# A change to a kernel

A Trainium2 kernel in raw Bass. Each change is traced through the code before it is run; then its result is given, and at the end why.

## The inputs

From the reference program:

~~~python
kernel_name = 'mk_seq_preln_d2_jaxref_r8_4b84d8'
~~~

The reference program's inputs, by name, type and shape:

~~~text
L0_attn_in_features: float32 [16, 256, 128]
L0_attn_Wq: float32 [128, 128]
L0_attn_Wk: float32 [128, 128]
L0_attn_Wv: float32 [128, 128]
L0_attn_Wo: float32 [128, 128]
L0_ffn_router_w: float32 [128, 8]
L0_ffn_router_b: float32 [8]
L0_ffn_w1: float32 [8, 128, 512]
L0_ffn_b1: float32 [8, 512]
L0_ffn_w2: float32 [8, 512, 128]
L0_ffn_b2: float32 [8, 128]
L1_attn_wq: float32 [64, 128]
L1_attn_wk: float32 [64, 128]
L1_attn_wv: float32 [64, 128]
L1_attn_wo: float32 [128, 64]
L1_ffn_w_gate: float32 [128, 8]
L1_ffn_b_gate: float32 [8]
L1_ffn_W1: float32 [8, 128, 512]
L1_ffn_b1: float32 [8, 512]
L1_ffn_W2: float32 [8, 512, 128]
L1_ffn_b2: float32 [8, 128]
~~~

## The kernel

This version passes the check below. Parts that the changes do not touch are left out, as marked.

~~~python
import concourse.bass as bass
from concourse import mybir
from concourse.alu_op_type import AluOpType as ALU
from contextlib import ExitStack
F32 = mybir.dt.float32
BF16 = mybir.dt.bfloat16
I32 = mybir.dt.int32
ACT = mybir.ActivationFunctionType
AX = mybir.AxisListType
P = 128
NSEQ, S, D = 16, 256, 128
TPS = S // P
NT = NSEQ * TPS
H, DH = 16, 8
NQ = H // 4
EPS = 1e-5
NPART = 3
# ... lines 18 to 20 left out
def counts(value):
    return not isinstance(value, int) or value > 0
def value(eng, v):
    return v if isinstance(v, int) else eng.to_reg(v)
def load_inputs(nc, t, dram):
    with ExitStack() as ctx:
        loaded = ctx.enter_context(nc.semaphore("loaded"))
        iota_base = ctx.enter_context(nc.semaphore("iota_base"))
        zeroed = ctx.enter_context(nc.semaphore("zeroed"))
# ... lines 30 to 32 left out
        def _(sp):
            n = 0
            for half in range(2):
                tiles = slice(half * NT // 2, (half + 1) * NT // 2)
                sp.dma_start(t["x"][:, tiles, :], dram["x"].rearrange("(t p) d -> p t d", p=P)[:, tiles, :]).then_inc(x_loaded[half], 16)
            for name in ("wq0", "wk0", "wv0", "wo0", "wr0", "wr1", "wq1", "wkv1", "wo1", "cst", "tri", "ids"):
                sp.dma_start(t[name][:], dram[name]).then_inc(loaded, 16)
                n += 1
            for name in ("br0", "br1"):
                sp.dma_start(t[name][:], dram[name].to_broadcast([P, E])).then_inc(loaded, 16)
                n += 1
            for name in ("b2r0", "b2r1"):
                sp.dma_start(t[name][:].rearrange("p e d -> p (e d)"), dram[name].to_broadcast([P, E * D])).then_inc(loaded, 16)
                n += 1
            sp.wait_ge(loaded, 16 * n)
            sp.dma_start(t["wpack0"][:], dram["wpack0"]).then_inc(t["packs_loaded"], 16)
# ... lines 49 to 66 left out
        def _(dve):
# ... lines 68 to 78 left out
            nc.vector.tensor_copy(t["before"][:], t["tri"][:, 0:P])
            nc.vector.tensor_copy(t["onesb"][:], t["tri"][:, P:2 * P])
def norm_scales(nc, t):
    with ExitStack() as ctx:
# ... lines 83 to 89 left out
        def _(dve):
# ... lines 91 to 98 left out
            nc.vector.scalar_tensor_tensor(out=tmp[:, 3, :], in0=tmp[:, 1, :], scalar=1.0 / D, in1=tmp[:, 2, :],
                                           op0=ALU.mult, op1=ALU.add).then_inc(var_ready, 1)
            dve.wait_ge(std_ready, 1)
            nc.vector.reciprocal(rstd[:], tmp[:, 4, :])
        @block.scalar
        def _(act):
            act.wait_ge(var_ready, 1)
            nc.scalar.activation(tmp[:, 4, :], tmp[:, 3, :], ACT.Sqrt, bias=t["eps"][:]).then_inc(std_ready, 1)
# ... lines 107 to 112 stand in the diff
        def sb(name, shape, dt):
            return ctx.enter_context(nc.sbuf_tensor(name, shape, dt))
# ... lines 115 to 121 stand in the diff
        mres = sb("mres", [P, TPS, H], F32)
        mpad = sb("mpad", [P, TPS, P], BF16)
        mparts = mpad[:, :, 0:NPART * H].rearrange("p s (a h) -> p s a h", h=H)
        mT = sb("mT", [NPART * H, S], BF16)
        pT = [sb(f"pT{u}", [P, 3 * 512], F32) for u in range(NQ)]
        oT = [sb(f"oT{i}", [P, NQ, S], F32) for i in range(2)]
        rcp = sb("rcp", [P, TPS, H], F32)
        on = sb("on", [P, TPS, D], F32)
        onT = sb("onT", [D, S], F32)
        qst, kst, vaug = t["qst"], t["kst"], t["vaug"]
        ident, identb = t["ident"], t["identb"]
        max_ps = ctx.enter_context(nc.psum_tensor("max_ps", [P, 2, 512], F32))
        sc_ps = ctx.enter_context(nc.psum_tensor("sc_ps", [P, 3, 512], F32))
        av_ps = ctx.enter_context(nc.psum_tensor("av_ps", [P, 512], F32))
        mix_ps = ctx.enter_context(nc.psum_tensor("mix_ps", [P, 2, 512], F32))
        xn_ready, xnT_done, xnT_ready = sem("xn_ready"), sem("xnT_done"), sem("xnT_ready")
        qk_done, part1_ready, resid_ready = sem("qk_done"), sem("part1_ready"), sem("resid_ready")
        part2_ready, parts_ready = sem("part2_ready"), sem("parts_ready")
        parts_stored = [sem(f"parts_stored{i}") for i in range(2)]
        stack_loaded = [sem(f"stack_loaded{i}") for i in range(NB)]
# ... lines 142 to 145 left out
        mT_done, mT_ready, mrows_loaded = sem("mT_done"), sem("mT_ready"), sem("mrows_loaded")
        v_done, v_ready = sem("v_done"), sem("v_ready")
        scores_done, probs_ready, av_done, oT_ready = sem("scores_done"), sem("probs_ready"), sem("av_done"), sem("oT_ready")
        o_done, rcp_ready, on_ready = sem("o_done"), sem("rcp_ready"), sem("on_ready")
        onT_done, onT_ready, out_done, x_added = sem("onT_done"), sem("onT_ready"), sem("out_done"), sem("x_added")
        stats_done = sem("stats_done")
        def unit_heads(k):
            return (0, 4 * k, 4) if k < 4 else (1, 2 * (k - 4), 2)
        block = ctx.enter_context(nc.Block())
# ... lines 155 to 164 stand in the diff
        @block.tensor
        def _(pe):
            def transpose_x(c, r, reduced):
                pe.wait_ge(xn_ready, c + 1)
                if reduced is not None:
                    pe.wait_ge(unit_reduced, reduced)
                elif c > 0:
                    pe.wait_ge(xnT_ready, c)
                for s in range(TPS):
                    last = nc.tensor.transpose(max_ps[:, 0, s * P:(s + 1) * P], xn[:, s, :], ident[:])
                last.then_inc(xnT_done, 1)
            def project_qk(c, r, reduced):
                pe.wait_ge(xnT_ready, c + 1)
                if reduced is not None:
# ... lines 179 to 186 stand in the diff
                    pe.wait_ge(v_ready, c)
# ... lines 188 to 194 stand in the diff
                if k == 0:
                    pe.wait_ge(stack_loaded[r], transfers(c, r, NB, LD))
                    if counts(c):
                        pe.wait_ge(mT_ready, c)
                if k in (0, 2):
                    pe.wait_ge(xnT_ready, projected)
                if k in (1, 3):
                    pe.wait_ge(resid_ready, projected)
                if counts(c * NU + k - 1):
                    pe.wait_ge(unit_reduced, c * NU + k - 1)
                s, h0, n = unit_heads(k)
                keys = P * (s + 1)
                bank = max_ps[:, k % 2, :].rearrange("p (h k) -> p h k", k=keys)
                nc.tensor.matmul(bank[:, :, keys - P:keys], identb[:], t["mask_qk"][:, 0:n, :],
                                 start=True, stop=False, skip_group_check=True)
                for j in range(n):
                    last = nc.tensor.matmul(bank[:, j, :], qst[r][0:KS, h0 + j, s * P:(s + 1) * P],
                                            kst[r][0:KS, h0 + j, 0:keys], start=False, stop=True, skip_group_check=True)
                last.then_inc(unit_done, 1)
            def transpose_max(c):
                pe.wait_ge(mparts_ready, c + 1)
                out = max_ps[:, 0, :].bitcast(BF16)
# ... lines 217 to 219 left out
            def scores(c, r, u):
                if u == 0:
                    pe.wait_ge(stack_loaded[r], transfers(c, r, NB, LD))
                    pe.wait_ge(mrows_loaded, (c + 1) * 16)
                if counts(c * NQ + u):
                    pe.wait_ge(probs_ready, c * NQ + u)
                for bk in range(3):
                    keys = slice(0, P) if bk < 2 else slice(P, S)
                    if bk < 2:
                        diag = sc_ps[:, bk, :].rearrange("p (h q) -> p h q", q=S)[:, :, 0:P]
                        nc.tensor.matmul(diag, identb[:], t["mask_kq"][:, 0:2, :], start=True, stop=False, skip_group_check=True)
                        for n in range(2):
                            h = 4 * u + 2 * bk + n
                            last = nc.tensor.matmul(sc_ps[:, bk, n * S:(n + 1) * S], kst[r][0:KM, h, keys],
                                                    qst[r][0:KM, h, :], start=False, stop=True, skip_group_check=True)
                    else:
                        nc.tensor.matmul(sc_ps[:, 2, :].rearrange("p (h q) -> p h q", q=P), identb[:], t["mask_kq"][:],
                                         start=True, stop=False, skip_group_check=True)
                        for n in range(4):
                            last = nc.tensor.matmul(sc_ps[:, 2, n * P:(n + 1) * P], kst[r][0:KM, 4 * u + n, keys],
                                                    qst[r][0:KM, 4 * u + n, P:S], start=False, stop=True, skip_group_check=True)
                last.then_inc(scores_done, 1)
            def values(c, r, heads):
                for h in heads:
                    u, j = h // 4, h % 4
                    if j == 0:
                        if u == 0:
                            pe.wait_ge(v_ready, c + 1)
                        pe.wait_ge(probs_ready, c * NQ + u + 1)
# ... lines 249 to 251 left out
                    col = (u % 2) * S
                    rows = slice(32 * j, 32 * j + 32)
                    nc.tensor.matmul(av_ps[rows, col:col + S], vaug[r % 2][:, 0, h, :], pT[u][:, j * S:(j + 1) * S],
                                     start=True, stop=False, tile_position=(0, 32 * j))
                    last = nc.tensor.matmul(av_ps[rows, col + P:col + S], vaug[r % 2][:, 1, h, :],
                                            pT[u][:, 4 * S + j * P:4 * S + (j + 1) * P], start=False, stop=True,
# ... lines 258 to 260 left out
            def transpose_o(c, r):
# ... lines 262 to 266 left out
                for s in range(TPS):
                    for u in range(NQ):
                        last = nc.tensor.transpose(mix_ps[:, s, u * P:(u + 1) * P], oT[r % 2][:, u, s * P:(s + 1) * P], ident[:])
                last.then_inc(o_done, 1)
            def t_v(c):
                return c + 2 if not isinstance(c, int) else min(c + 2, NSEQ)
            def transpose_on(c):
                pe.wait_ge(on_ready, c + 1)
                for s in range(TPS):
                    last = nc.tensor.transpose(mix_ps[:, 0, s * P:(s + 1) * P], on[:, s, :], ident[:])
                last.then_inc(onT_done, 1)
            def project_out(c):
                pe.wait_ge(onT_ready, c + 1)
                for s in range(TPS):
                    last = nc.tensor.matmul(mix_ps[:, 0, S + s * P:S + (s + 1) * P], onT[:, s * P:(s + 1) * P],
# ... lines 282 to 301 stand in the diff
                    values(b - 1, before, range(14, 15))
                next_units(0)
                if s4:
# ... lines 305 to 314 stand in the diff
                scores(b, r, 1)
                values(b, r, range(0, 2))
                next_units(3)
                values(b, r, range(2, 4))
                next_units(4)
                scores(b, r, 2)
                next_units(5)
                values(b, r, range(4, 6))
                next_units(6)
                values(b, r, range(6, 8))
                next_units(7)
                scores(b, r, 3)
                if s4:
                    transpose_on(b - 1)
                next_units(8, 9)
                values(b, r, range(8, 10))
                next_units(10, 11)
                values(b, r, range(10, 12))
                if s2:
                    project_v(b + 1, after, b)
                if s4:
                    project_out(b - 1)
# ... lines 337 to 339 left out
                transpose_on(b)
                project_out(b)
            run(pe, body, prologue, tail)
        @block.scalar
# ... lines 344 to 354 stand in the diff
                    act.wait_ge(parts_stored[1 - r % 2], transfers(c - 1, 1 - r % 2, 2, WR))
                nc.scalar.copy(parts[:, :, 0, :], max_ps[:, 1, :].rearrange("p (w s) -> p w s", w=2)).then_inc(part1_ready, 1)
            def copy_mT(c, r):
                act.wait_ge(mT_done, c + 1)
                if counts(c * 16):
# ... lines 360 to 367 stand in the diff
                if counts((c - 1) * NQ + u + 1):
                    act.wait_ge(av_done, (c - 1) * NQ + u + 1)
                nc.scalar.activation(pT[u][:], sc_ps[:].rearrange("p a s -> p (a s)"), ACT.Exp,
                                     scale=float(DH) ** -0.5).then_inc(probs_ready, 1)
            def copy_onT(c):
                act.wait_ge(onT_done, c + 1)
                if counts(c):
# ... lines 375 to 390 stand in the diff
                if s4:
                    copy_onT(b - 1)
                if s2:
                    copy_mT(b + 1, (r + 1) % NB)
            def tail(b, r):
                copy_onT(b)
            run(act, body, prologue, tail)
        @block.vector
        def _(dve):
            def normalise(c):
                if counts(c):
                    dve.wait_ge(xnT_done, c)
                for s in range(TPS):
                    i = c * TPS + s
                    last = nc.vector.tensor_scalar(xn[:, s, :], x[:, bass.ds(i, 1), :].rearrange("p a d -> p (a d)"),
                                                   mean[:, bass.ds(i, 1)], rstd[:, bass.ds(i, 1)], ALU.subtract, ALU.mult)
                last.then_inc(xn_ready, 1)
            def residual(c):
                dve.wait_ge(part1_ready, c + 1)
                if counts(c):
                    dve.wait_ge(parts_ready, c)
                nc.vector.tensor_tensor(resid[:], max_ps[:, 1, :].rearrange("p (w s) -> p w s", w=2), parts[:, :, 0, :],
                                        ALU.subtract).then_inc(resid_ready, 1)
                dve.wait_ge(resid_ready, c + 1)
                nc.vector.tensor_copy(parts[:, :, 1, :], resid[:]).then_inc(part2_ready, 1)
            def take_v(c, r):
                dve.wait_ge(v_done, c + 1)
                if counts(NQ * (c - 1)):
                    dve.wait_ge(av_done, NQ * (c - 1))
                nc.vector.tensor_copy(vaug[r % 2][:, :, :, 0:DH].rearrange("p s h d -> p (s h) d"),
                                      mix_ps[:, 1, 0:S].rearrange("p (g d) -> p g d", d=DH)).then_inc(v_ready, 1)
            def reduce_unit(c, k):
                dve.wait_ge(unit_done, c * NU + k + 1)
# ... lines 424 to 429 left out
                nc.vector.reduce_max(mx[:, s, h0:h0 + n], max_ps[:, k % 2, :].rearrange("p (h k) -> p h k", h=n),
                                     axis=AX.X).then_inc(unit_reduced, 1)
            def split_max(c):
                dve.wait_ge(unit_reduced, NU * (c + 1))
# ... lines 434 to 438 left out
                                               op0=ALU.mult, op1=ALU.subtract).then_inc(msplit, 1)
                dve.wait_ge(msplit, 3 * c + 2)
                nc.vector.tensor_copy(mparts[:, :, 1, :], mres[:]).then_inc(msplit, 1)
                dve.wait_ge(msplit, 3 * c + 3)
# ... lines 443 to 449 stand in the diff
            def normalise_o(c):
                dve.wait_ge(o_done, c + 1)
                o = mix_ps[:].rearrange("p s (h r) -> p s h r", r=32)
                if counts(c):
# ... lines 454 to 460 left out
            def add_x(c):
                dve.wait_ge(out_done, c + 1)
                xs = x[:, bass.ds(c * TPS, TPS), :].rearrange("p s d -> p (s d)")
                nc.vector.tensor_tensor(xs, mix_ps[:, 0, S:2 * S], xs, ALU.add).then_inc(x_added, 1)
                dve.wait_ge(x_added, c + 1)
                for s in range(TPS):
                    last = nc.vector.bn_stats(t["stats"][:, bass.ds(c * TPS + s, 1), :], x[:, bass.ds(c * TPS + s, 1), :])
# ... lines 468 to 474 stand in the diff
                for k in range(NU):
                    reduce_unit(0, k)
                split_max(0)
            def body(b, r, s1=True, s2=True, s4=True):
                def next_units(*ks):
                    if s2:
# ... lines 481 to 492 stand in the diff
                take_oT(b, r, 0)
                next_units(7, 8, 9, 10, 11)
                if s2:
                    split_max(b + 1)
                    take_v(b + 1, (r + 1) % NB)
                if s4:
                    add_x(b - 1)
# ... lines 500 to 503 left out
            run(dve, body, prologue, tail)
        @block.gpsimd
        def _(pool):
            def other_parts(c):
                pool.wait_ge(part2_ready, c + 1)
# ... lines 509 to 519 stand in the diff
            def store_parts(c, r):
                p = r % 2
                ready, readers = value(sp, c + 1), value(sp, transfers(c - 2, (r - 2) % NB, NB, LD))
                sp.wait_ge(parts_ready, ready)
                if counts(readers):
                    sp.wait_ge(stack_loaded[(r - 2) % NB], readers)
                sp.dma_start(scratch[p].rearrange("w a d h s -> (d h) (w a) s"), parts[:].rearrange("p w a s -> p (w a) s")
                             ).then_inc(parts_stored[p], 16)
            def load_stack(c, r):
                p = r % 2
                stored, read = value(sp, transfers(c, p, 2, WR)), value(sp, NQ * (c - 3))
                sp.wait_ge(parts_stored[p], stored)
                if counts(read):
                    sp.wait_ge(scores_done, read)
                for i in range(NPART):
                    rows = slice(NPART * i * DH, NPART * (i + 1) * DH)
                    sp.dma_start(kst[r][rows, :, :], scratch[p][1].rearrange("a d h s -> (a d) (h s)")).then_inc(stack_loaded[r], 16)
                for i in range(NPART):
                    for a in range(NPART):
                        rows = slice((NPART * i + a) * DH, (NPART * i + a + 1) * DH)
                        sp.dma_start(qst[r][rows, :, :], scratch[p][0, i].rearrange("d h s -> d (h s)")).then_inc(stack_loaded[r], 16)
            cleared = t["queue"].rearrange("(c p r) d -> c p (r d)", c=NSEQ, p=P)
            def clear_queue(c):
                sp.dma_start(cleared[bass.ds(c, 1), :, :].rearrange("a p f -> p (a f)"), t["nothing"][:]).then_inc(t["queue_cleared"], 16)
            def prologue():
                for c in range(2):
                    store_parts(c, c)
                    load_stack(c, c)
            def body(b, r, s1=True, s2=True, s4=True):
                if s1:
                    store_parts(b + 2, (r + 2) % NB)
                    load_stack(b + 2, (r + 2) % NB)
                clear_queue(b)
            run(sp, body, prologue, lambda b, r: None)
E, FF = 8, 512
FC = FF // P
RT = 2 * P
PK = 2 * FF + FC
NOWHERE = 1 << 20
GT = 8
# ... lines 560 to 563 left out
def route(nc, t, slots, w):
# ... lines 565 to 572 left out
    with ExitStack() as ctx:
        def sb(name, shape, dt):
            return ctx.enter_context(nc.sbuf_tensor(f"{name}_{w}", shape, dt))
        def ps(name, shape):
            return ctx.enter_context(nc.psum_tensor(f"{name}_{w}", shape, F32))
        def sem(name):
            return ctx.enter_context(nc.semaphore(name))
        xr = [sb(f"xr{i}", [P, GT, slots, D + 1], F32) for i in range(NG)]
        xrT = [sb(f"xrT{i}", [P, GH * P], F32) for i in range(2)]
        seats = sb("seats", [P, slots, NT], mybir.dt.uint32)
        lg = sb("lg", [P, NT, E], F32)
        cand, l2 = sb("cand", [P, GT, E], F32), sb("l2", [P, GT, E], F32)
        top, cmax = sb("top", [P, 2, NT], F32), sb("cmax", [P, GT], F32)
        gtmp, gexp = sb("gtmp", [P, 3, NT], F32), sb("gexp", [P, NT, E], F32)
        pick = sb("pick", [P, J + 1, E], BF16)
        place, posf = sb("place", [P, J, E], F32), sb("posf", [P, J], F32)
        filled = sb("filled", [P, E], F32)
        tcmp, tl, ends = sb("tcmp", [P, E, 16], F32), sb("tl", [P, E], F32), sb("ends", [P, E], F32)
        past, here = sb("past", [P, NTL, E], F32), sb("here", [P, NTL, E], F32)
        ef, first, row, left = sb("ef", [P, NTL], F32), sb("first", [P, NTL], F32), sb("row", [P, NTL], F32), sb("left", [P, NTL], F32)
        padf = sb("padf", [P, NTL, 2], F32)
# ... lines 594 to 604 left out
        def _(dve):
# ... lines 606 to 610 left out
            def normalise(g):
                par = g
                nc.vector.tensor_copy(xr[par][:, :, :, D:D + 1].bitcast(I32).rearrange("p t k a -> p t (k a)"),
                                      t["ids"][:, g * GT:(g + 1) * GT, 0:slots])
                for k in range(GT):
                    i = g * GT + k
                    nc.vector.tensor_scalar(xr[par][:, k, 0, 0:D], x[:, i, :], mean[:, i:i + 1], rstd[:, i:i + 1],
                                            ALU.subtract, ALU.mult).then_inc(xr_ready, 1)
# ... lines 619 to 649 left out
            dve.wait_ge(t["queue_cleared"], 16 * NSEQ)
# ... lines 651 to 654 left out
            normalise(0)
            normalise(1)
            for g in range(NG):
                choose(g)
                seat(g)
                if g + 2 < NG:
                    normalise(g + 2)
# ... lines 662 to 696 left out
        def _(act):
            for g in range(NG):
                for h in range(2):
# ... lines 700 to 703 left out
                    nc.scalar.copy(xrT[h][:], xT_ps[h][:]).then_inc(xT_ready, 1)
                if slots == 2:
                    act.wait_ge(xr_ready, GT * (g + 1))
                    nc.scalar.copy(xr[g][:, :, 1, 0:D], xr[g][:, :, 0, 0:D]).then_inc(both_ready, 1)
# ... lines 708 to 713 left out
        def _(pe):
            def logits(g):
                for h in range(2):
# ... lines 717 to 720 left out
                    for k in range(GH):
                        last = nc.tensor.transpose(xT_ps[h][:, k * P:(k + 1) * P], xr[g][:, h * GH + k, 0, 0:D], t["ident"][:])
# ... lines 723 to 731 left out
            def rank(g):
# ... lines 733 to 736 left out
                nc.tensor.matmul(rank_ps[:].rearrange("p j e -> p (j e)"), t["before"][:], pick[:].rearrange("p j e -> p (j e)"),
# ... lines 738 to 749 left out
        def _(pool):
            pool.wait_ge(t["queue_cleared"], 16 * NSEQ)
# ... lines 752 to 762 left out
def experts(nc, t, slots, w, ys):
    NTL, pads, tidx, queue = n_tiles(slots), t["pads"], t["tidx"], t["queue"]
    ident, wpack = t["ident"], t[f"wpack{w}"]
    with ExitStack() as ctx:
        def sb(name, shape, n=2, dt=F32):
            return [ctx.enter_context(nc.sbuf_tensor(f"{name}{i}_{w}", shape, dt)) for i in range(n)]
        def ps(name, shape):
            return ctx.enter_context(nc.psum_tensor(f"{name}_{w}", shape, F32))
        def sem(name):
            return ctx.enter_context(nc.semaphore(name))
        xt, xT, hT, yt = sb("xt", [P, 2, D + 1], 4), sb("xT", [P, RT]), sb("hT", [P, FC, RT]), sb("yt", [P, 2, D])
        b2r = t[f"b2r{w}"]
        w1, w2 = sb("w1b", [P, FF + FC]), sb("w2b", [P, FF])
        go = sb("go", [P, 2], 4, I32)
# ... lines 777 to 785 left out
        def run(eng, body):
            for i in range(4):
                body(i, i)
            with eng.Fori(1, (NTL - 3) // 4) as i:
                for r in range(4):
                    body(i * 4 + r, r)
            for i in range(NTL - 3, NTL + 2):
                body(i, i % 4)
        def has(i):
            return not isinstance(i, int) or 0 <= i < NTL
# ... lines 796 to 798 left out
        def _(pool):
            last_place = pool.to_reg(slots * NT * P - 1)
            def scatter(i, par, r):
                ready = value(pool, i + 1)
# ... lines 803 to 809 left out
            def body(i, r):
                if has(i - 2):
                    scatter(i - 2, r % 2, (r + 2) % 4)
            run(pool, body)
# ... lines 814 to 816 left out
        def _(sp):
            def load(i, r):
                row = sp.value_load(tidx[0:1, 1, bass.ds(i, 1)], min_val=0, max_val=E * CAP - RT)
                free = value(sp, i - 3)
                if counts(free):
                    sp.wait_ge(xT_done, free)
                    sp.wait_ge(go_ready, free)
                sp.dma_start(xt[r][:].rearrange("p s d -> p (s d)"),
# ... lines 825 to 827 left out
            def body(i, r):
                if has(i + 3):
                    load(i + 3, (r + 3) % 4)
            run(sp, body)
        @block.vector
        def _(dve):
            def expert(i):
                return nc.vector.value_load(tidx[0:1, 0, bass.ds(i, 1)], min_val=0, max_val=E - 1)
            def take_go(i, r):
                dve.wait_ge(xt_loaded[r], gathered(i, r))
                if not isinstance(i, int) or i >= 4:
                    dve.wait_ge(y_stored[r % 2], (i - 2 - r % 2) * 16)
                nc.vector.tensor_tensor(go[r][:].unsqueeze(2), xt[r][:, :, D:D + 1].bitcast(I32), pads[:, bass.ds(i * 2, 2)].unsqueeze(2),
# ... lines 841 to 858 left out
            def take_y(i, par):
                e = expert(i)
                dve.wait_ge(y_done, i + 1)
                if not isinstance(i, int) or i >= 2:
                    dve.wait_ge(y_stored[par], (i - par) * 16)
                bias = b2r[:, bass.ds(e, 1), :].to_broadcast([P, 2, D])
                nc.vector.tensor_tensor(yt[par][:], y_ps[par][:, 0:RT].rearrange("p (s d) -> p s d", d=D), bias,
# ... lines 866 to 869 left out
            def body(i, r):
                par = r % 2
                if has(i + 1):
                    copy_w1(i + 1, 1 - par)
                    take_xT(i + 1, 1 - par)
                if has(i - 1):
                    take_go(i - 1, (r - 1) % 4)
                if has(i - 2):
                    take_y(i - 2, par)
                if has(i):
                    copy_w2(i, par)
            run(dve, body)
        @block.scalar
        def _(act):
# ... lines 884 to 891 left out
            def body(i, r):
                par = r % 2
                if has(i):
                    relu(i, par)
            run(act, body)
        @block.tensor
        def _(pe):
            def transpose_in(i, r):
# ... lines 900 to 902 left out
                for s in range(2):
                    last = nc.tensor.transpose(xT_ps[:, s * P:(s + 1) * P], xt[r][:, s, 0:D], ident[:])
# ... lines 905 to 914 left out
            def second(i, par):
# ... lines 916 to 919 left out
                for s in range(2):
                    for c in range(FC):
                        last = nc.tensor.matmul(y_ps[par][:, s * D:(s + 1) * D], hT[par][:, c, s * P:(s + 1) * P],
                                                w2[par][:, c * D:(c + 1) * D], start=(c == 0), stop=(c == FC - 1))
                last.then_inc(y_done, 1)
            transpose_in(0, 0)
            def body(i, r):
                par = r % 2
                first = isinstance(i, int) and i == 0
                if first:
                    hidden(i, par)
                if has(i + 1):
                    transpose_in(i + 1, (r + 1) % 4)
                if has(i) and not first:
                    hidden(i, par)
                if has(i - 1):
                    second(i - 1, 1 - par)
            run(pe, body)
def combine(nc, t, slots, w, ys, out=None):
# ... lines 939 to 944 left out
    with ExitStack() as ctx:
        back = ctx.enter_context(nc.sbuf_tensor(f"back_{w}", [P, slots, NT, D], F32))
# ... lines 947 to 951 left out
        def _(sp):
            for c in range(NCH):
                for k in range(slots):
                    sp.dma_start(back[:, k, c * CT:(c + 1) * CT, :], ys_v[k, c]).then_inc(loaded[c], 16)
            if out is not None:
                for c in range(NCH):
                    sp.wait_ge(added[slots - 1], (c + 1) * CT)
                    sp.dma_start(out_v[c], x[:, c * CT:(c + 1) * CT, :]).then_inc(stored, 16)
                sp.wait_ge(stored, 16 * NCH)
# ... lines 961 to 985 left out
DL = 64
def linear_attention(nc, t, dram):
    x, mean, rstd, ident = t["x"], t["mean"], t["rstd"], t["ident"]
    LAST = 4
    with ExitStack() as ctx:
        def sb(name, shape):
            return [ctx.enter_context(nc.sbuf_tensor(f"{name}{i}", shape, F32)) for i in range(2)]
        def ps(name, shape):
            return ctx.enter_context(nc.psum_tensor(name, shape, F32))
        def sem(name):
            return ctx.enter_context(nc.semaphore(name))
        xn, xnT, kv = sb("lxn", [P, TPS, D]), sb("lxnT", [D, S]), sb("lkv", [P, TPS, 2 * DL])
        qT = [ctx.enter_context(nc.sbuf_tensor(f"lqT{i}", [DL, S], F32)) for i in range(4)]
        eT, f = sb("leT", [DL, P]), sb("lf", [DL, D])
# ... lines 1000 to 1002 left out
        zeroed, xn_ready, x_done, xnT_ready = sem("zeroed"), sem("xn_ready"), sem("x_done"), sem("xnT_ready")
# ... lines 1004 to 1006 left out
        def has(i):
            return not isinstance(i, int) or 0 <= i < NSEQ
        def run(eng, body):
            for i in range(6):
                body(i, i % 4)
            with eng.Fori(1, NSEQ // 4 - 1) as i:
                for r in range(4):
                    body(i * 4 + (2 + r), (2 + r) % 4)
            for i in range(NSEQ - 2, NSEQ + LAST):
                body(i, i % 4)
        @block.sync
        def _(sp):
            sp.dma_start(t["wpack1"][:], dram["wpack1"]).then_inc(t["packs_loaded"], 16)
        @block.vector
        def _(dve):
            def normalise(i, r):
                if counts(i - 1):
                    dve.wait_ge(x_done, i - 1)
                for s in range(TPS):
                    k = i * TPS + s
                    last = nc.vector.tensor_scalar(xn[r % 2][:, s, :], x[:, bass.ds(k, 1), :].rearrange("p a d -> p (a d)"),
                                                   mean[:, bass.ds(k, 1)], rstd[:, bass.ds(k, 1)], ALU.subtract, ALU.mult)
                last.then_inc(xn_ready, 1)
            def add_x(i, r):
                dve.wait_ge(o_done, i + 1)
                xs = x[:, bass.ds(i * TPS, TPS), :].rearrange("p s d -> p (s d)")
                nc.vector.tensor_tensor(xs, o_ps[r % 2][:, 0:S], xs, ALU.add).then_inc(x_added, 1)
# ... lines 1034 to 1039 left out
            normalise(0, 0)
            def body(i, r):
                if has(i + 1) and not (isinstance(i, int) and i + 1 >= NSEQ):
                    normalise_next(i, r)
                if has(i - 4):
                    add_x(i - 4, r)
            def normalise_next(i, r):
                normalise(i + 1, r + 1)
            run(dve, body)
        @block.scalar
        def _(act):
            act.wait_ge(zeroed, 2)
            def body(i, r):
                if has(i - 3):
                    if counts(i - 2):
                        act.wait_ge(f_done, i - 2)
                    if counts(i - 4):
                        act.wait_ge(o_done, i - 4)
                    nc.scalar.mul(f[(r + 1) % 2][:], f_ps[0:DL, 0:D], (3.0 / DL) ** 0.5).then_inc(f_ready, 1)
                if has(i - 2):
                    if counts(i - 1):
                        act.wait_ge(e_done, i - 1)
                    if counts(i - 4):
                        act.wait_ge(f_done, i - 4)
                    nc.scalar.copy(eT[r % 2][:, 0:DL], e_ps[0:DL, 0:DL]).then_inc(e_ready, 1)
                if has(i - 1):
                    p = (r + 1) % 2
                    if counts(i):
                        act.wait_ge(qkv_done, i)
                    if counts(i - 3):
                        act.wait_ge(e_done, i - 3)
                    if counts(i - 4):
                        act.wait_ge(o_done, i - 4)
                    nc.scalar.copy(qT[(r + 3) % 4][:], qkv_ps[p][0:DL, 0:S])
                    nc.scalar.copy(kv[p][:].rearrange("p s d -> p (s d)"), qkv_ps[p][:, S:2 * S]).then_inc(qkv_ready, 1)
                if has(i):
                    act.wait_ge(x_done, i + 1)
                    if counts(i - 1):
                        act.wait_ge(qkv_done, i - 1)
                    nc.scalar.copy(xnT[r % 2][:], x_ps[:, 0:S]).then_inc(xnT_ready, 1)
            run(act, body)
        @block.tensor
        def _(pe):
            def body(i, r):
                p, q = r % 2, (r + 1) % 2
                if has(i - 4):
                    if counts(i - 3):
                        pe.wait_ge(f_ready, i - 3)
                    if counts(i - 5):
                        pe.wait_ge(x_added, i - 5)
                    for s in range(TPS):
                        last = nc.tensor.matmul(o_ps[p][:, s * P:(s + 1) * P], qT[r % 4][:, s * P:(s + 1) * P], f[p][:],
                                                start=True, stop=True)
                    last.then_inc(o_done, 1)
                if has(i - 3):
                    if counts(i - 2):
                        pe.wait_ge(e_ready, i - 2)
                    if counts(i - 3):
                        pe.wait_ge(f_ready, i - 3)
                    nc.tensor.matmul(f_ps[:, 0:D], eT[q][:], t["wo1"][:], start=True, stop=True).then_inc(f_done, 1)
                if has(i - 2):
                    if counts(i - 1):
                        pe.wait_ge(qkv_ready, i - 1)
                    if counts(i - 2):
                        pe.wait_ge(e_ready, i - 2)
                    for s in range(TPS):
                        last = nc.tensor.matmul(e_ps[0:DL, 0:DL], kv[p][:, s, DL:2 * DL], kv[p][:, s, 0:DL],
                                                start=(s == 0), stop=(s == TPS - 1))
                    last.then_inc(e_done, 1)
                if has(i - 1):
                    if counts(i):
                        pe.wait_ge(xnT_ready, i)
                    if counts(i - 2):
                        pe.wait_ge(qkv_ready, i - 2)
                    nc.tensor.matmul(qkv_ps[q][0:DL, 0:S], t["wq1"][:], xnT[q][:], start=True, stop=True)
                    for s in range(TPS):
                        last = nc.tensor.matmul(qkv_ps[q][:, S + s * P:S + (s + 1) * P], xnT[q][:, s * P:(s + 1) * P],
                                                t["wkv1"][:], start=True, stop=True)
                    last.then_inc(qkv_done, 1)
                if has(i):
                    pe.wait_ge(xn_ready, i + 1)
                    if counts(i):
                        pe.wait_ge(xnT_ready, i)
                    for s in range(TPS):
                        last = nc.tensor.transpose(x_ps[:, s * P:(s + 1) * P], xn[p][:, s, :], ident[:])
                    last.then_inc(x_done, 1)
            run(pe, body)
def program(nc, dram):
    ys = nc.dram_tensor("expert_rows", (2 * NT * P, D), F32).ap()
    scratch = [nc.dram_tensor(f"parts_scratch{i}", (2, NPART, DH, H, S), BF16).ap() for i in range(2)]
    with ExitStack() as ctx:
        t = {"queue": nc.dram_tensor("expert_queues", (E * CAP, D + 1), F32).ap(), "packs_loaded": ctx.enter_context(nc.semaphore("packs_loaded")),
             "queue_cleared": ctx.enter_context(nc.semaphore("queue_cleared"))}
# ... lines 1133 to 1135 left out
        alloc(ctx, ("x", [P, NT, D], F32), ("stats", [P, NT, 6], F32), ("mean", [P, NT], F32), ("rstd", [P, NT], F32),
              ("ntmp", [P, 5, NT], F32), ("eps", [P, 1], F32), ("ident", [P, P], F32), ("identb", [P, P], BF16),
              ("wr0", [D, E], F32), ("br0", [P, E], F32), ("wr1", [D, E], F32), ("br1", [P, E], F32), ("b2r0", [P, E, D], F32), ("b2r1", [P, E, D], F32),
              ("cst", [P, NCST], F32), ("ids", [P, NT, 2], I32), ("tri", [P, 2 * P], F32), ("before", [P, P], BF16), ("onesb", [P, P], BF16),
              ("wq1", [D, DL], F32), ("wkv1", [D, 2 * DL], F32), ("wo1", [DL, D], F32),
              ("gates", [P, 2, NT], F32), ("pads", [P, 2 * n_tiles(2)], I32), ("tidx", [P, 2, n_tiles(2)], I32),
              ("wpack0", [P, E, PK], F32))
        with ExitStack() as c1:
            alloc(c1, ("wq0", [D, D], F32), ("wk0", [D, D], F32), ("wv0", [D, D], F32), ("wo0", [D, D], F32),
# ... lines 1145 to 1202 left out
~~~

## The check

Each version is built for the chip and then run in the instruction-level simulator with its race detector on. The run must end, and the outputs must be finite and agree with the reference within bounds. A version can fail by a data race, a semaphore race, a deadlock, NaN or inf, wrong values, a read of memory that it has not written, or a refusal by the build. The simulator fills memory that was never written with NaN and refuses most reads of bytes that still belong to an earlier tile.

## Change 1, to the kernel above

~~~diff
--- before.py
+++ after.py
@@ -107,6 +107,7 @@
 def causal_attention(nc, t, scratch):
     NU = 12
     NB = 4
+    LEAD = 3
     WR, LD = 1, NPART + NPART * NPART
     x, mean, rstd = t["x"], t["mean"], t["rstd"]
     with ExitStack() as ctx:
@@ -115,7 +116,7 @@
         def sem(name):
             return ctx.enter_context(nc.semaphore(name))
         xn = sb("xn", [P, TPS, D], F32)
-        xnT = [sb(f"xnT{i}", [D, S], F32) for i in range(2)]
+        xnT = [sb(f"xnT{i}", [D, S], F32) for i in range(NB)]
         parts = sb("parts", [P, 2, NPART, S], BF16)
         resid = sb("resid", [P, 2, S], F32)
         mx = sb("mx", [P, TPS, H], F32)
@@ -155,10 +156,10 @@
         def run(eng, body, prologue, tail):
             prologue()
             body(0, 0, s4=False)
-            body(1, 1)
             with eng.Fori(0, (NSEQ - 4) // NB) as i:
-                for k in range(2, 2 + NB):
+                for k in range(1, 1 + NB):
                     body(i * NB + k, k % NB)
+            body(NSEQ - 3, (NSEQ - 3) % NB, s1=False)
             body(NSEQ - 2, (NSEQ - 2) % NB, s1=False)
             body(NSEQ - 1, (NSEQ - 1) % NB, s1=False, s2=False)
             tail(NSEQ - 1, (NSEQ - 1) % NB)
@@ -179,8 +180,8 @@
                     pe.wait_ge(unit_reduced, reduced)
                 elif c > 0:
                     pe.wait_ge(resid_ready, c)
-                nc.tensor.matmul(max_ps[:, 1, 0:S], t["wq0"][:], xnT[r % 2][:], start=True, stop=True)
-                nc.tensor.matmul(max_ps[:, 1, S:2 * S], t["wk0"][:], xnT[r % 2][:], start=True, stop=True).then_inc(qk_done, 1)
+                nc.tensor.matmul(max_ps[:, 1, 0:S], t["wq0"][:], xnT[r][:], start=True, stop=True)
+                nc.tensor.matmul(max_ps[:, 1, S:2 * S], t["wk0"][:], xnT[r][:], start=True, stop=True).then_inc(qk_done, 1)
             def project_v(c, r, normed):
                 pe.wait_ge(xnT_ready, c + 1)
                 if counts(c):
@@ -188,7 +189,7 @@
                 if counts(normed):
                     pe.wait_ge(on_ready, normed)
                 for s in range(TPS):
-                    last = nc.tensor.matmul(mix_ps[:, 1, s * P:(s + 1) * P], xnT[r % 2][:, s * P:(s + 1) * P],
+                    last = nc.tensor.matmul(mix_ps[:, 1, s * P:(s + 1) * P], xnT[r][:, s * P:(s + 1) * P],
                                             t["wv0"][:], start=True, stop=True)
                 last.then_inc(v_done, 1)
             def unit(c, r, k, projected):
@@ -282,20 +283,21 @@
                                             t["wo0"][:], start=True, stop=True)
                 last.then_inc(out_done, 1)
             def prologue():
-                for c in range(2):
+                for c in range(LEAD):
                     transpose_x(c, c, None)
                     project_qk(c, c, None)
                 project_v(0, 0, 0)
                 for k in range(NU):
-                    unit(0, 0, k, 2)
+                    unit(0, 0, k, LEAD)
                 transpose_max(0)
             def body(b, r, s1=True, s2=True, s4=True):
-                before, after, later = (r - 1) % NB, (r + 1) % NB, (r + 2) % NB
-                seen = b + 3 if s1 else NSEQ
+                before, after, later = (r - 1) % NB, (r + 1) % NB, (r + LEAD) % NB
+                earlier = b + LEAD if not isinstance(b, int) else min(b + LEAD, NSEQ)
+                seen = b + LEAD + 1 if s1 else NSEQ
                 def next_units(*ks):
                     if s2:
                         for k in ks:
-                            unit(b + 1, after, k, b + 2 if k < 2 else seen)
+                            unit(b + 1, after, k, earlier if k < 2 else seen)
                 if s4:
                     values(b - 1, before, range(12, 14))
                     transpose_max(b)
@@ -305,10 +307,10 @@
                     values(b - 1, before, range(15, 16))
                 next_units(1)
                 if s1:
-                    transpose_x(b + 2, later, NU * (b + 1) + 1)
+                    transpose_x(b + LEAD, later, NU * (b + 1) + 1)
                 scores(b, r, 0)
                 if s1:
-                    project_qk(b + 2, later, NU * (b + 1) + 2)
+                    project_qk(b + LEAD, later, NU * (b + 1) + 2)
                 if s4:
                     transpose_o(b - 1, before)
                 next_units(2)
@@ -344,11 +346,11 @@
         def _(act):
             def copy_xT(c, r):
                 act.wait_ge(xnT_done, c + 1)
-                if counts(c - 1):
-                    act.wait_ge(v_done, c - 1)
-                if counts(c - 1):
-                    act.wait_ge(qk_done, c - 1)
-                nc.scalar.copy(xnT[r % 2][:], max_ps[:, 0, 0:S]).then_inc(xnT_ready, 1)
+                if counts(c - NB + 1):
+                    act.wait_ge(v_done, c - NB + 1)
+                if counts(c - NB + 1):
+                    act.wait_ge(qk_done, c - NB + 1)
+                nc.scalar.copy(xnT[r][:], max_ps[:, 0, 0:S]).then_inc(xnT_ready, 1)
             def first_part(c, r):
                 act.wait_ge(qk_done, c + 1)
                 if counts(c):
@@ -360,8 +362,6 @@
                     act.wait_ge(mrows_loaded, c * 16)
                 nc.scalar.copy(mT[:], max_ps[:, 0, :].bitcast(BF16)[0:NPART * H, 0:S]).then_inc(mT_ready, 1)
                 act.wait_ge(mT_ready, c + 1)
-                if counts(NQ * (c - 3)):
-                    act.wait_ge(scores_done, NQ * (c - 3))
                 act.dma_start(qst[r][KS:KM, :, :], mT[:]).then_inc(mrows_loaded, 16)
             def exp(c, u):
                 act.wait_ge(scores_done, c * NQ + u + 1)
@@ -375,16 +375,16 @@
                     act.wait_ge(out_done, c)
                 nc.scalar.copy(onT[:], mix_ps[:, 0, 0:S]).then_inc(onT_ready, 1)
             def prologue():
-                for c in range(2):
+                for c in range(LEAD):
                     copy_xT(c, c)
                     first_part(c, c)
                 copy_mT(0, 0)
             def body(b, r, s1=True, s2=True, s4=True):
                 if s1:
-                    copy_xT(b + 2, (r + 2) % NB)
+                    copy_xT(b + LEAD, (r + LEAD) % NB)
                 exp(b, 0)
                 if s1:
-                    first_part(b + 2, (r + 2) % NB)
+                    first_part(b + LEAD, (r + LEAD) % NB)
                 exp(b, 1)
                 exp(b, 2)
                 exp(b, 3)
@@ -443,7 +443,7 @@
                 nc.vector.tensor_tensor(mparts[:, :, 2, :], mres[:], mparts[:, :, 1, :], ALU.subtract).then_inc(mparts_ready, 1)
             def take_oT(c, r, pair):
                 dve.wait_ge(av_done, NQ * c + 2 * pair + 2)
-                if counts(c - 1):
+                if pair == 0 and counts(c - 1):
                     dve.wait_ge(o_done, c - 1)
                 nc.vector.tensor_copy(oT[r % 2][:, 2 * pair:2 * pair + 2, :].rearrange("p u s -> p (u s)"),
                                       av_ps[:]).then_inc(oT_ready, 1)
@@ -468,7 +468,7 @@
                 last.then_inc(stats_done, 1)
             def prologue():
                 nc.vector.memset(mpad[:], 0.0)
-                for c in range(2):
+                for c in range(LEAD):
                     normalise(c)
                     residual(c)
                 take_v(0, 0)
@@ -481,12 +481,12 @@
                         for k in ks:
                             reduce_unit(b + 1, k)
                 if s1:
-                    normalise(b + 2)
+                    normalise(b + LEAD)
                 next_units(0, 1)
                 if s4:
                     take_oT(b - 1, (r - 1) % NB, 1)
                 if s1:
-                    residual(b + 2)
+                    residual(b + LEAD)
                 if s4:
                     normalise_o(b - 1)
                 next_units(2, 3, 4, 5, 6)
@@ -509,11 +509,11 @@
                 nc.gpsimd.tensor_tensor(parts[:, :, 2, :], resid[:], parts[:, :, 1, :],
                                         ALU.subtract).then_inc(parts_ready, 1)
             def prologue():
-                other_parts(0)
-                other_parts(1)
+                for c in range(LEAD):
+                    other_parts(c)
             def body(b, r, s1=True, s2=True, s4=True):
                 if s1:
-                    other_parts(b + 2)
+                    other_parts(b + LEAD)
             run(pool, body, prologue, lambda b, r: None)
         @block.sync
         def _(sp):
~~~

### Trace

1. Hunks in order.
 - `LEAD = 3` is added.
 - `xnT` grows from 2 to `NB` = 4 buffers of [128, 256] F32, which adds 2 x 1 KiB per partition.
 - `run` has fixed bodies 0, 13, 14, 15 and a loop over k = 1..4. `s1=False` now starts at 13.
 - `project_qk` and `project_v` index `xnT[r]`.
 - PE prologue runs 3 chunks. PE body uses `b + LEAD`, `earlier` and `seen`, touching `max_ps` banks 0 and 1.
 - `copy_xT` waits `c - NB + 1` on `v_done` and `qk_done`.
 - `copy_mT` loses its `scores_done` wait before the DMA into `qst[r][KS:KM]`.
 - ACT prologue and body move to `LEAD`.
 - `take_oT` waits `o_done` only for pair 0.
 - DVE and Pool prologues and bodies move to `LEAD`.
 - The last hunk ends at `def _(sp):`, so the SP functions stay as printed.

2. Trip count of `run`. `Fori(0, (16 - 4) // 4)` makes 3 trips of k = 1..4, so b = 1..12. With body 0 before and 13, 14, 15 after, every b in 0..15 runs once. `s1` is true for b = 0..12 only. Before the change it was true for b = 0..13.

3. Residues in the loop. `k % NB` for k = 1..4 gives 1, 2, 3, 0, which equals b % 4 since `i * NB` adds multiples of 4. The ring index agrees with the chunk.

4. Does `xnT[r]` lose its writer guard? `copy_xT(c)` overwrites the buffer of chunk c - 4. Its readers are `project_qk(c-4)` and `project_v(c-4)`, whose counts end at c - 3. The waits `v_done >= c - NB + 1` and `qk_done >= c - NB + 1` are exactly c - 3. For c = 3 nothing is needed, and for c = 4 the wait is 1. Guarded.

5. Is the removed `scores_done` wait in `copy_mT` needed? The DMA writes the max rows of `qst[r]`, last read by `scores(c-4)`. ACT ran `exp(c-4, 3)` earlier, with `act.wait_ge(scores_done, c * NQ + u + 1)`, which for chunk c - 4 is 4(c-3). The same engine already waited for that value before issuing this DMA, so the removed line was a repeat. At b = 1 it would have been a symbolic 4 * (-1), which accounts for its removal.

6. `take_oT` pair 1. Pair 0 of chunk c runs in body c on DVE and waits `o_done >= c - 1`, meaning `transpose_o(c-2)` has read `oT[r % 2]`. Pair 1 of the same chunk runs in body c + 1 on the same engine, after that wait was met. The dropped wait adds nothing.

7. Bank use at distance 3. In the prologue `transpose_x(2)` waits `xnT_ready >= 2` and `project_qk(2)` waits `resid_ready >= 2`. Then `unit(0, 0, 0, 3)` waits `xnT_ready >= 3` and unit 1 waits `resid_ready >= 3`, so both banks are emptied first. In body b, units 0 and 1 wait on `earlier` = b + 3, produced one body before. Unit 2 waits `xnT_ready >= b + 4` and unit 3 `resid_ready >= b + 4`, matching chunk b + 3 projected in this body. At b = 13 both become 16, reached in body 12.

8. Single `parts` buffer. `first_part(c)` waits `parts_stored[1 - r % 2]` for chunk c - 1. Prologue: `first_part(2)` needs the store of chunk 1, which SP issues in its prologue loop `for c in range(2)`. Body 0: `first_part(3)` needs the store of chunk 2, which SP issues in its body 0 by `store_parts(b + 2, ...)`. That store needs `parts_ready >= 3`, made by Pool's prologue. A middle trip, b = 6: `first_part(9)` needs store 8, issued by SP in body 6 after `parts_ready >= 9` from body 5. No cycle and no overwrite here.

9. `load_stack(c)` for c = b + 2 waits `scores_done >= NQ * (c - 3)`, the readers of `kst[r]` and `qst[r]` four chunks back. For c = 3 in the first loop trip the value is 0, which is harmless.

10. Question: does SP reach the last chunk? SP's body is `if s1: store_parts(b + 2, ...); load_stack(b + 2, ...)`. With its prologue it covers chunks 0 and 1, then b = 0..12 gives 2..14. Bodies 13, 14 and 15 have `s1` false and only run `clear_queue`. Chunk 15 is neither stored nor loaded. The other engines do produce it: `other_parts(b + LEAD)` at b = 12 is chunk 15, so `parts_ready` reaches 16 with nobody storing it.

11. Consequence on PE. Body 14 has `s2` true, so `next_units(0)` calls `unit(15, 3, 0, 16)`. For k = 0 it executes `pe.wait_ge(stack_loaded[r], transfers(c, r, NB, LD))`. Semaphore `stack_loaded[3]` receives 12 DMAs of 16 per chunk, from chunks 3, 7 and 11: 3 x 192 = 576. The body of `transfers` is left out, but a value covering chunk 15 as the fourth load in this slot is 768. Nothing else printed increments that semaphore; the mT DMA increments `mrows_loaded`.

12. The wait cannot be met. DVE then sits in `reduce_unit(15, 0)` on `unit_done`, ACT runs out of `scores_done`, and SP simply finishes its stream. The attention block never closes.

13. Space: 2 KiB more per partition; the total cannot be formed from the printed lines, and the growth is small.

14. Weighing: the guards in steps 4 to 9 hold, so no race is expected before body 14. The missing chunk 15 in SP is certain on every schedule. The forecast is a hang with PE waiting on `stack_loaded[3]`.

Verdict before the run: it deadlocks (chance of passing: 3 in 100).

### Result

The version deadlocked.

~~~text
DeadlockException: Deadlock detected!
simulate(): machine quiescent with 5 timeline(s) still parked — deadlock:
  The program has branches, so an instruction said to be still to come may never run.
  Core 0: PE is stuck at I-1544 (EventSemaphore, just before kernel.py:209): stack_loaded3 (Sem123) is 576 and must be >= 768. Everything found on this core that adds to it has run; SP I-3155 (DMACopy, kernel.py:540) is the last in program order.
  Core 0: ACT is stuck at I-2099 (EventSemaphore, just before kernel.py:370): scores_done (Sem133) is 56 and must be >= 57. PE I-1573 (Matmult, kernel.py:240) would add 1, but comes 26 instructions after I-1544, where PE is stuck; 7 more instructions would add to it.
  Core 0: DVE is stuck at I-2959 (EventSemaphore, just before kernel.py:430): unit_done (Sem124) is 180 and must be >= 181. PE I-1550 (Matmult, kernel.py:212) would add 1, but comes 6 instructions after I-1544, where PE is stuck; 11 more instructions would add to it.
  Core 0: SP is stuck at I-3270 (EventSemaphore, just after kernel.py:543): barrier_Pool_Activation_PE_DVE_SP_release (Sem97) is 0 and must be >= 1. PL I-3273 (EventSemaphore) would add 4, but comes 1 instruction after I-3272, where PL is stuck; 10 more instructions would add to it.
  Core 0: PL is stuck at I-3272 (EventSemaphore): barrier_Pool_Activation_PE_DVE_SP_gather (Sem96) is 1 and must be >= 4. DVE I-3267 (Drain, just before kernel.py:91) would add 1, but comes 49 instructions after I-2959, where DVE is stuck; 42 more instructions would add to it.
~~~

## Trying a fix

Steps 10 and 11 found it: PE is held at `stack_loaded3`, 576 against 768, because SP keeps distance 2 in `prologue` and `body`. A repair has to supply the load of chunk 15, so both SP places take `LEAD`; `run` stays as the change wrote it.

~~~diff
--- before.py
+++ after.py
@@ -543,11 +543,11 @@
                 sp.dma_start(cleared[bass.ds(c, 1), :, :].rearrange("a p f -> p (a f)"), t["nothing"][:]).then_inc(t["queue_cleared"], 16)
             def prologue():
-                for c in range(2):
+                for c in range(LEAD):
                     store_parts(c, c)
                     load_stack(c, c)
             def body(b, r, s1=True, s2=True, s4=True):
                 if s1:
-                    store_parts(b + 2, (r + 2) % NB)
-                    load_stack(b + 2, (r + 2) % NB)
+                    store_parts(b + LEAD, (r + LEAD) % NB)
+                    load_stack(b + LEAD, (r + LEAD) % NB)
                 clear_queue(b)
             run(sp, body, prologue, lambda b, r: None)
~~~

SP then stores and loads chunks 0 to 2 in its prologue and 3 to 15 in bodies 0 to 12. `load_stack(b + 3)` waits for `scores_done` at 4b, which the scores of chunk b - 1 complete one body earlier, so ring reuse is guarded and no cycle forms. `first_part(2)` needs only store 1. The remaining risk is a hidden fault in the last bodies or a later phase, which the deadlock kept from running; it looks small. Chance of passing: 92 in 100.

The patched version passed the check.

The run confirms that the attention block and the later phases complete with all 16 chunks stored and loaded; the patched version was not run on a chip. The patch cures the fault: it adds the missing transfers of chunk 15, with only the waits that `store_parts` and `load_stack` already carry for every chunk. It gives up no part of the change, and the printed SP lines show no further place at distance 2. The removed `scores_done` wait and the `take_oT` condition passed only together, so neither hunk is proven alone.

## Why change 1 failed

Every waited count needs its increments, a rule that comes from the code and the message. Before the change the SP lines were protected by `s1` holding through b = 13, since 13 + 2 = 15. A chip would hang too (not run): the Trainium skill's page "Debugging Trainium Hangs" lists unsatisfiable semaphore waits as a cause.

The trace in hindsight. The forecast of a deadlock was right. Steps 10 and 11 decided it and hold. Step 11 rested on the left-out body of `transfers` for its threshold; the message settles that value. Step 12 foresaw where DVE and ACT would starve, and the message confirms both. Steps 4 to 9 could not be fully judged by a deadlock in body 14. The patched version ran to the end with the race detector on and leaves their guards as the change wrote them, so its pass supports them together, with SP now one chunk further ahead than steps 8 and 9 assumed.

To carry over. When the lookahead of a software pipeline changes, or the set of bodies in which its producer flag holds, list for each engine that works under that flag the chunks covered by its prologue plus its flagged bodies, and check that each list holds every chunk once, up to the last. An engine whose function the diff does not touch needs the same count.
